# A change to a kernel

A Trainium2 kernel in raw Bass. Each change is traced through the code before it is run; then its result is given, and at the end why.

## The inputs

From the reference program:

~~~python
kernel_name = 'mk_flamingo_gated_d1_seqx_r4_2eb7bf'
~~~

The reference program's inputs, by name, type and shape:

~~~text
x: float32 [16, 256, 512]
ctx_2048: float32 [16, 256, 512]
g_xattn: float32 [1]
g_ffn: float32 [1]
L0_xattn_Wq: float32 [512, 2048]
L0_xattn_Wk: float32 [512, 2048]
L0_xattn_Wv: float32 [512, 2048]
L0_xattn_Wo: float32 [2048, 512]
L0_ffn_w_gate: float32 [2048, 512]
L0_ffn_w_up: float32 [2048, 512]
L0_ffn_w_down: float32 [512, 2048]
L0_ffn_ln_weight: float32 [2048]
~~~

## The kernel

This version passes the check below. Parts that the changes do not touch are left out, as marked.

~~~python
from contextlib import ExitStack
import numpy as np
import concourse.bass as bass
from concourse import mybir
F32 = mybir.dt.float32
F16 = mybir.dt.float16
BF16 = mybir.dt.bfloat16
I32 = mybir.dt.int32
U32 = mybir.dt.uint32
ALU = mybir.AluOpType
ACT = mybir.ActivationFunctionType
AX = mybir.AxisListType
ALL_MAX = bass.bass_isa.ReduceOp.max
ALL_ADD = bass.bass_isa.ReduceOp.add
P = 128
HI, LO = 0, 1
PAIRS = ((HI, HI), (HI, LO), (LO, HI))
LN_EPS, QUANT_EPS, RMS_EPS = 1e-5, 1e-5, 1e-6
QP = 127.0
MAGIC = 1.5 * 2.0 ** 23
EXP_BITS = 0x7F800000
TOP = 14
LN_SCALE = 2.0 ** 11
PROJ_SCALE = 2.0 ** -24
V_SCALE = 2.0 ** -19
# ... lines 26 to 32 stand in the diff
    NH = HD_ALL // HD
    NT = S // P
    KT = D // P
    Q = 4
# ... lines 37 to 53 stand in the diff
        xcT = sb("xcT", [P, 2, 2, 2, KT, S], F16)
        xraw = sb("xraw", [P, NT, D], F32)
        craw = sb("craw", [P, NT, D], F32)
        resid = sb("resid", [P, NT, D], F32)
        split = sb("split", [P, NT, 2, D], F16)
        QK = sb("QK", [P, 2, 2, 2 * S], F16)
        Pf = sb("Pf", [P, 2, NT, S], F32)
        Ps = sb("Ps", [P, 2, 2, NT, S], F16)
        PT = sb("PT", [P, 2, NT, S], F16)
        ident = sb("ident", [P, P], F16)
# ... lines 64 to 68 left out
        gsb = sb("gsb", [P, 2], F32)
        kqk = sb("kqk", [P, 2], F32)
        cmax = sb("cmax", [P, 4], F32)
        bscl = sb("bscl", [P, 8], F32)
# ... lines 73 to 81 left out
        ps = [ctx.enter_context(nc.psum_tensor(f"ps{i}", [P, 512], F32)) for i in range(8)]
        QKp, Sp, PTp, Op, MISC = ps[0:2], ps[2:4], ps[4], ps[5], ps[6:8]
        PTp16 = PTp[:, :].bitcast(F16)
        w_in = {n: [sem(f"w_in_{n}{c}") for c in range(4)] for n in "vkq"}
        wo_in = [sem(f"wo_in{slot}") for slot in range(2)]
        wpart_done, wsq_done, wtot_done = sem("wpart_done"), sem("wsq_done"), sem("wtot_done")
# ... lines 88 to 91 left out
        gate_in, gate_tanh, konst_a, konst_done = sem("gate_in"), sem("gate_tanh"), sem("konst_a"), sem("konst_done")
        ident_zero, ident_done, power_done = sem("ident_zero"), sem("ident_done"), sem("power_done")
        x_in, c_in, resid_in, x1_out = sem("x_in"), sem("c_in"), sem("resid_in"), sem("x1_out")
# ... lines 95 to 99 left out
        qk_done, qk_hi, qk_lo = sem("qk_done"), sem("qk_hi"), sem("qk_lo")
        v_done, v_hi, v_lo = sem("v_done"), sem("v_hi"), sem("v_lo")
        s_done, mx_done, nb_done, exp_done = sem("s_done"), sem("mx_done"), sem("nb_done"), sem("exp_done")
        ssc_done, rinv_done, p_hi, p_lo = sem("ssc_done"), sem("rinv_done"), sem("p_hi"), sem("p_lo")
        pt_done, pt_out, pv_done, o_hi, o_lo = (sem(n) for n in ("pt_done", "pt_out", "pv_done", "o_hi", "o_lo"))
        y_done, y_out = sem("y_done"), sem("y_out")
        dve_passed, pool_passed = sem("dve_passed"), sem("pool_passed")
# ... lines 107 to 109 left out
        x1_tiles = x1.rearrange("b (t p) d -> b p t d", p=P)
        w_dram = {n: w.rearrange("(t p) n -> p t n", p=P) for n, w in (("k", wk), ("q", wq), ("v", wv))}
        wo_dram = wo.rearrange("(h p) n -> p h n", p=P)
        ORDER = "vkqo"
        CHUNKS, CW = 4, KT * 512
# ... lines 115 to 126 left out
        def wait(e, s, v):
            if not isinstance(v, int) or v > 0:
                e.wait_ge(s, v)
# ... lines 130 to 150 left out
        NALL = NB * NH
# ... lines 152 to 156 left out
        def _(sp):
# ... lines 158 to 168 left out
            def store_x1(b):
                wait(sp, y_out, NT * (b + 1))
                sp.dma_start(x1_tiles[b], resid[:, :, :]).then_inc(x1_out, 16)
            def load_weight(n):
                for c in range(CHUNKS):
                    if n == "q":
                        sp.wait_ge(whi_done, c + 1)
                        sp.wait_ge(wlo_done, c + 1)
                    sp.dma_start(staged(n, c), w_dram[n][:, :, c * 512:(c + 1) * 512]).then_inc(w_in[n][c], 16)
            load_x(0)
            load_c(0)
            sp.dma_start(gsb[:, 0:1], gate.rearrange("(a n) -> a n", a=1).to_broadcast([P, 1])).then_inc(gate_in, 16)
# ... lines 181 to 183 left out
            for s in range(2 * CHUNKS):
                if 2 <= s < 6:
                    sp.wait_ge(wsq_done, CHUNKS + s - 1)
                elif s >= 6:
                    sp.wait_ge(wo_lo, s - 5)
                c = s % CHUNKS
                sp.dma_start(wo_slot(s).rearrange("p (h n) -> p h n", h=Q), wo_dram[:, c * Q:(c + 1) * Q, :]).then_inc(wo_in[s % 2], 16)
# ... lines 191 to 196 left out
            with sp.Fori(1, NB - 2) as b:
                load_x(b + 2)
                load_c(b + 2)
                store_x1(b - 1)
                load_resid(b)
# ... lines 202 to 212 stand in the diff
            nc.gpsimd.affine_select(out=ident[:, :], in_=ident[:, :], compare_op=ALU.not_equal, fill=1.0, base=0,
                                    pattern=[[-1, P]], channel_multiplier=1).then_inc(ident_done, 1)
            pool.wait_ge(power_done, 2)
# ... lines 216 to 219 left out
            def split_x_low(b):
                for t in range(NT):
                    wait(pool, split_hi, 2 * NT * b + t + 1)
                    nc.gpsimd.tensor_tensor(split[:, t, LO, :], xraw[:, t, :], split[:, t, HI, :], ALU.subtract).then_inc(split_lo, 1)
            def ctxt_max(b):
                wait(pool, cexp_done, b)
                wait_apart(pool, cmax_done, b + 1, pool_passed)
                nc.gpsimd.partition_all_reduce(cmax[:, 1:2], cmax[:, 0:1], P, ALL_MAX).then_inc(call_done, 1)
            def weight_bound(j):
                pool.wait_ge(wmax_done, j + 1)
                if ORDER[j] in "kq":
                    nc.gpsimd.partition_all_reduce(wall[:, j:j + 1], wmax[:, j:j + 1], P, ALL_MAX).then_inc(wall_done, 1)
                else:
                    nc.gpsimd.partition_all_reduce(wmax[:, j:j + 1], wmax[:, j:j + 1], P, ALL_ADD).then_inc(wtot_done, 1)
                    pool.wait_ge(wtot_done, j // 3 + 1)
                    nc.gpsimd.tensor_tensor(wall[:, j:j + 1], wmax[:, j:j + 1], power[:, 1:2], ALU.pow).then_inc(wall_done, 1)
            def wo_low(c):
                pool.wait_ge(wo_hi, c + 1)
                nc.gpsimd.tensor_tensor(wo_split(LO, c), wo_slot(c), wo_split(HI, c), ALU.subtract).then_inc(wo_lo, 1)
# ... lines 239 to 253 left out
            wo_low(2)
            x_rstd(2)
            wo_low(3)
# ... lines 257 to 262 stand in the diff
                for t in range(NT):
                    wait(act, xn_done, NT * b + t + 1)
                    wait(act, turned, 2 * NT * b - NT + t + 1)
                    nc.scalar.activation(split[:, t, HI, :], xraw[:, t, :], ACT.Copy).then_inc(split_hi, 1)
            def split_c(b):
                for t in range(NT):
                    wait(act, cscl_done, b + 1)
                    wait(act, turned, 2 * NT * b + t + 1)
                    nc.scalar.activation(split[:, t, HI, :], craw[:, t, :], ACT.Copy, scale=cmax[:, 3:4]).then_inc(split_hi, 1)
            def v_unit(u, group):
                for t in range(NT):
                    wait(act, v_done, NT * u + t + 1)
                    nc.scalar.activation(V[:, HI, t, bass.ds(group * 512, 512)], MISC[t][:, :], ACT.Copy,
                                         scale=V_SCALE).then_inc(v_hi, 1)
            def weight_squares(j, c, junk, junk_free):
                n = ORDER[j]
# ... lines 279 to 285 left out
                nc.scalar.activation(junk, src, ACT.Square, accum_out=wpart[:, j, c:c + 1]).then_inc(wsq_done, 1)
            def split_weight(j, c):
                act.wait_ge(wscl_done, j + 1)
                if j == 2:
                    act.wait_ge(wlo_done, 2 * CHUNKS)
                nc.scalar.activation(split_of(ORDER[j], HI, c), staged(ORDER[j], c), ACT.Copy, scale=wscl[:, j:j + 1]).then_inc(whi_done, 1)
# ... lines 292 to 319 left out
            def softmax(n, i):
                wait(act, nb_done, n + 1)
                wait(act, p_lo, n - 1)
                for t in range(NT):
                    last = nc.scalar.activation(Pf[:, i % 2, t, :], Sp[i % 2][:, t * S:(t + 1) * S], ACT.Exp,
                                                bias=nb_[:, i % 2, t:t + 1], scale=bscl[:, 0:1],
                                                accum_out=ssum[:, i % 2, t:t + 1])
# ... lines 327 to 335 left out
            def o_high(n, h):
                wait(act, pv_done, n + 1)
                nc.scalar.activation(OT[:, bass.ds(h, 1), HI, :].rearrange("p a q -> p (a q)"), Op[:, 0:S], ACT.Copy,
                                     scale=1.0 / PROB_SCALE).then_inc(o_hi, 1)
            def head_step(n, b, k, i, first_quad, with_v):
                live = lambda lag: not first_quad or i >= lag
                quad0 = isinstance(k, int)
                last_batch = isinstance(b, int) and b == NB - 1
                if i > 0:
                    qk_high(n - 1, i - 1)
                if live(4):
                    if i == 0 and not quad0:
                        wait(act, y_done, NT * b)
                        if isinstance(b, int) and b == 0:
                            act.wait_ge(wo_lo, CHUNKS)
# ... lines 351 to 355 left out
                if quad0 and i == 3 and not last_batch:
# ... lines 357 to 359 left out
                if i == 3:
                    qk_high(n, i)
                    if with_v:
                        v_unit(b * NQ + k + 3, 3 if quad0 else k - 1)
                if first_quad and i == 1:
                    split_wo(0)
                    split_wo(1)
                if first_quad and i == 2:
# ... lines 368 to 373 stand in the diff
                    o_high(n - 4, NH - 4 + lag)
                    if lag < 2:
                        softmax(n - 2, n % 2)
# ... lines 377 to 382 stand in the diff
                wait(dve, x_in, 16 * (b + 1))
                for t in range(NT):
                    nc.vector.bn_stats(bn[:, t, :], xraw[:, t, :]).then_inc(bn_done, 1)
                for t in range(NT):
                    wait_apart(dve, bn_done, NT * b + t + 1, dve_passed)
# ... lines 388 to 391 left out
            def norm_x(b):
# ... lines 393 to 395 left out
                for t in range(NT):
                    wait(dve, rs_done, NT * b + t + 1)
                    nc.vector.tensor_scalar(xraw[:, t, :], xraw[:, t, :], mv[:, t, 0:1], rstd[:, t, 1:2],
                                            ALU.subtract, ALU.mult).then_inc(xn_done, 1)
            def power_of_two(src, clipped, exp2, scl, sems, count, floor=TINY):
                all_done, clip_done, e_done, s_done_ = sems
                wait(dve, all_done, count)
                nc.vector.tensor_scalar_max(clipped, src, floor).then_inc(clip_done, 1)
                wait(dve, clip_done, count)
                nc.vector.tensor_scalar(exp2.bitcast(I32), clipped.bitcast(I32), EXP_BITS, None, ALU.bitwise_and).then_inc(e_done, 1)
                wait(dve, e_done, count)
                nc.vector.tensor_scalar(scl.bitcast(I32), exp2.bitcast(I32), -1.0, float((254 + TOP) << 23),
                                        ALU.mult, ALU.add).then_inc(s_done_, 1)
            def ctxt_max(b):
                wait(dve, c_in, 16 * (b + 1))
                nc.vector.tensor_reduce(cmax[:, 0:1], craw[:, :, :], AX.XY, ALU.max, apply_absolute_value=True).then_inc(cmax_done, 1)
# ... lines 412 to 441 left out
            def weight_max(j, c):
                n = ORDER[j]
                dve.wait_ge(w_in[n][c], 16)
                nc.vector.tensor_reduce(wpart[:, j, c:c + 1], w_f32[STAGE[n]][:, c * CW:(c + 1) * CW], AX.X, ALU.max,
                                        apply_absolute_value=True).then_inc(wpart_done, 1)
            def weight_scale(j):
                by_max = ORDER[j] in "kq"
                if by_max:
                    dve.wait_ge(wpart_done, j * CHUNKS)
                else:
                    dve.wait_ge(wsq_done, (j // 3 + 1) * CHUNKS)
                nc.vector.tensor_reduce(wmax[:, j:j + 1], wpart[:, j, :], AX.X, ALU.max if by_max else ALU.add).then_inc(wmax_done, 1)
                power_of_two(wall[:, j:j + 1], bscl[:, 7:8], wexp[:, j:j + 1], wscl[:, j:j + 1],
                             (wall_done, wclip_done, wexp_done, wscl_done), j + 1, TINY if by_max else NORM_FLOOR)
# ... lines 456 to 493 left out
            def row_max(n, i):
                wait(dve, s_done, n + 1)
                nc.vector.tensor_reduce(mx[:, i % 2, :], Sp[i % 2][:, :].rearrange("p (t k) -> p t k", t=NT), AX.X, ALU.max).then_inc(mx_done, 1)
                wait(dve, mx_done, n + 1)
                nc.vector.tensor_scalar(nb_[:, i % 2, :], mx[:, i % 2, :], bscl[:, 1:2], None, ALU.mult).then_inc(nb_done, 1)
            def probabilities(n, i):
# ... lines 500 to 502 left out
                nc.vector.reciprocal(rinv[:, i % 2, :], ssc[:, i % 2, :]).then_inc(rinv_done, 1)
                wait(dve, rinv_done, n + 1)
                wait(dve, pt_done, n - 1)
                for t in range(NT):
                    last = nc.vector.tensor_scalar(Ps[:, i % 2, HI, t, :], Pf[:, i % 2, t, :], rinv[:, i % 2, t:t + 1], None, ALU.mult)
                last.then_inc(p_hi, 1)
                wait(dve, p_hi, n + 1)
                for t in range(NT):
                    last = nc.vector.scalar_tensor_tensor(Ps[:, i % 2, LO, t, :], Pf[:, i % 2, t, :], rinv[:, i % 2, t:t + 1],
                                                          Ps[:, i % 2, HI, t, :], ALU.mult, ALU.subtract)
                last.then_inc(p_lo, 1)
            def qk_low(n, i):
                wait(dve, qk_hi, n + 1)
                nc.vector.scalar_tensor_tensor(QK[:, i % 2, LO, :], QKp[i % 2][:, :], PROJ_SCALE, QK[:, i % 2, HI, :],
                                               ALU.mult, ALU.subtract).then_inc(qk_lo, 1)
            def o_low(n, h):
# ... lines 519 to 530 stand in the diff
                second = not (isinstance(b, int) and b >= NB - 2)
                last_batch = isinstance(b, int) and b == NB - 1
                if i > 0:
                    qk_low(n - 1, i - 1)
# ... lines 535 to 538 left out
                if live(1):
                    if quad0 and i == 1:
# ... lines 541 to 543 left out
                if first_quad:
                    if i == 0:
                        weight_scale(3)
# ... lines 547 to 559 left out
                if quad0 and i == 3:
# ... lines 561 to 572 left out
                    wait(dve, y_out, NT * b)
                    nc.vector.tensor_copy(bscl[:, 2:3], bscl[:, 5:6]).then_inc(oscl_done, 1)
                    if not last_batch:
# ... lines 576 to 578 left out
                if i == 3:
                    qk_low(n, i)
                    if with_v:
                        v_low(b * NQ + k + 3, 3 if quad0 else k - 1)
            def finish():
                for lag in range(LAG + 1):
                    n = NALL + lag
                    o_low(n - 4, NH - 4 + lag)
                    if lag < 2:
# ... lines 588 to 595 stand in the diff
                wait(pe, split_lo, 2 * NT * b + which * NT + t + 1)
                wait(pe, split_hi, 2 * NT * b + which * NT + t + 1)
                wait(pe, tenant[0], tenant[1] + t + 1)
                out = MISC[t][:, :].bitcast(F16)
                for part in (HI, LO):
                    for kt in range(KT):
                        last = nc.tensor.transpose(out[:, (part * KT + kt) * P:(part * KT + kt + 1) * P],
                                                   split[:, t, part, kt * P:(kt + 1) * P], ident[:, :])
                last.then_inc(turned, 1)
            def project(n, b, h, i, side):
                w = w_view["qk"[side]]
                par = b % 2
                for kt in range(KT):
# ... lines 609 to 615 left out
            def v_tiles(u, b, group, tenant):
                par = b % 2
                for t in range(NT):
# ... lines 619 to 626 left out
                    last.then_inc(v_done, 1)
# ... lines 628 to 652 left out
            def output(b, tenant):
                pe.wait_ge(wo_lo, CHUNKS)
                wait(pe, o_lo, NH * (b + 1))
                for t in range(NT):
                    wait(pe, tenant[0], tenant[1] + t + 1)
                    for h in range(NH):
                        for po, pw in PAIRS:
                            last = nc.tensor.matmul(MISC[t][:, :], OT[:, h, po, t * P:(t + 1) * P], wo_view[:, pw, h, :],
                                                    start=(h == 0 and (po, pw) == PAIRS[0]), stop=(h == NH - 1 and (po, pw) == PAIRS[-1]))
                    last.then_inc(y_done, 1)
# ... lines 663 to 670 left out
            def head_step(n, b, k, i, first_quad, with_v):
                live = lambda lag: not first_quad or i >= lag
                quad0 = isinstance(k, int)
                last_batch = isinstance(b, int) and b == NB - 1
# ... lines 675 to 685 left out
                if quad0 and i == 3:
# ... lines 687 to 691 left out
                    project(n, b, h, i, 1).then_inc(qk_done, 1)
                    if not last_batch:
                        turn(b + 1, 1, 1, tenant)
                else:
                    project(n, b, h, i, 1).then_inc(qk_done, 1)
                if live(3):
                    values(n - 3, back(k, i, 3))
                if quad0 and i == 1 and not last_batch:
                    for t in range(NT):
                        turn(b + 1, 0, t, (v_lo, NT * (b * NQ + 2)))
                if i == 3 and with_v:
                    u = b * NQ + k + 3
                    if quad0:
                        v_tiles(u, b, 3, tenant if last_batch else (turned_out, 2 * NT * (b + 1) + NT))
# ... lines 706 to 708 left out
            def finish():
                for lag in range(LAG):
                    n = NALL + lag
                    turn_probs(n - 3, (n - 3) % 2)
                    if lag < 1:
                        scores(n - 1, (n - 1) % 2)
# ... lines 715 to 723 stand in the diff
    NC = I // CH
    GROUP = 8
    XS = 6
    assert (KD, NC, KI) == (4, 4, 16) and TILES % 2 == 0
    with ExitStack() as ctx:
        def sb(name, shape, dt):
# ... lines 730 to 741 stand in the diff
        xq = sb("xq", [P, 2, D], BF16)
# ... lines 743 to 778 stand in the diff
        def wait_apart(e, s, v, passed):
            wait(e, s, v)
            e.sem_inc(passed, 1)
        def wait(e, s, v):
            if not isinstance(v, int) or v > 0:
                e.wait_ge(s, v)
# ... lines 785 to 796 left out
        def weight_dst(j, g):
            if j < 2:
                return (wgT, wuT)[j][:, :, g * 2 * P:(g + 1) * 2 * P]
            return wdT[:, 2 * g:2 * g + 2, :]
# ... lines 801 to 803 left out
        def _(sp):
            def load(t):
                wait(sp, stored, 16 * (t - XS + 1))
                sp.dma_start(x1t[:, bass.ds(t % XS, 1), :].rearrange("p a d -> p (a d)"), x1_tiles[bass.ds(t, 1)].rearrange("a p d -> p (a d)")).then_inc(x1_in, 16)
# ... lines 808 to 822 stand in the diff
            with sp.Fori(TILES - XS, TILES) as t:
                store(t)
            sp.wait_ge(stored, 16 * TILES)
        @block.gpsimd
        def _(pool):
            nc.gpsimd.memset(ident[:, :], 0.0).then_inc(ident_zero, 1)
            nc.gpsimd.memset(cst[:, 0:1], MAGIC).then_inc(cst_done, 1)
            nc.gpsimd.memset(cst[:, 1:2], -0.5).then_inc(cst_done, 1)
            nc.gpsimd.memset(cst[:, 2:3], LN_EPS).then_inc(cst_done, 1)
            pool.wait_ge(ident_zero, 1)
# ... lines 833 to 841 stand in the diff
                wait(pool, xs_done["veps"], t + 1)
                nc.gpsimd.tensor_tensor(xst[:, i, 8:9], xst[:, i, 15:16], cst[:, 1:2], ALU.pow).then_inc(xs_done["rstd"], 1)
            def round_x(t, i):
                wait_apart(pool, xs_done["scale"], t + 1, pool_passed)
                nc.gpsimd.tensor_scalar(xc[:, i, :], xc[:, i, :], xst[:, i, 12:13], MAGIC, ALU.mult, ALU.add).then_inc(xs_done["round"], 1)
                wait(pool, x_turned, t - 1)
                wait_apart(pool, xs_done["round"], t + 1, pool_passed)
                nc.gpsimd.tensor_scalar(xq[:, i, :], xc[:, i, :], -MAGIC, None, ALU.add).then_inc(xs_done["int"], 1)
            def hidden_rstd(t, i):
                wait(pool, hs_done["veps"], t + 1)
                nc.gpsimd.tensor_tensor(hst[:, i, 10:11], hst[:, i, 9:10], cst[:, 1:2], ALU.pow).then_inc(hs_done["rstd"], 1)
            def weighted(t, i, c):
# ... lines 854 to 857 left out
                nc.gpsimd.tensor_tensor(z[:, i, c * CH:(c + 1) * CH], hf[:, c % 2, :], lnw[:, c * CH:(c + 1) * CH], ALU.mult).then_inc(z_done, 1)
            def step(t, i, has=(1, 1, 1, 1, 1)):
# ... lines 860 to 866 left out
                if now:
                    weighted(t, i, 1)
                    weighted(t, i, 2)
# ... lines 870 to 881 stand in the diff
        def _(act):
# ... lines 883 to 901 stand in the diff
            def square(t, i, c):
                n = NC * t + c
                wait(act, h_done, n + 1)
# ... lines 905 to 907 left out
                nc.scalar.activation(junk[:, c % 2, :], hf[:, c % 2, :], ACT.Square, accum_out=hst[:, i, 4 + c:5 + c]).then_inc(sq_done, 1)
            def hT_copy(t):
                wait(act, y_done, t)
# ... lines 911 to 916 left out
            def silu(t, i, c):
# ... lines 918 to 920 left out
                if c == 0:
                    wait(act, xs_done["dq"], 2 * t + 2)
                nc.scalar.activation(sg[:, c % 2, :], Gp[c % 2][:, :], ACT.Silu, scale=xdq[:, i, 0:1]).then_inc(silu_done, 1)
# ... lines 924 to 941 left out
                    silu(t, i, 3)
                    square(t, i, 2)
            xT_copy(0, 0)
# ... lines 945 to 973 stand in the diff
                    nc.vector.tensor_copy(weight_dst(j, g), weight_src(g)).then_inc(wturned_dve, 1)
            def x_stats(t, i):
# ... lines 976 to 982 stand in the diff
                col = lambda a: xst[:, i, a:a + 1]
                slot = x1t[:, bass.ds(t % XS, 1), :].rearrange("p a d -> p (a d)")
                wait_apart(dve, S_["bn"], t + 1, dve_passed)
                nc.vector.bn_aggr(xst[:, i, 6:8], xst[:, i, 0:6]).then_inc(S_["mv"], 1)
                wait(dve, S_["mv"], t + 1)
                nc.vector.tensor_scalar(xc[:, i, :], slot, col(6), None, ALU.subtract).then_inc(S_["centred"], 1)
            def x_max(t, i):
                S_ = xs_done
                col = lambda a: xst[:, i, a:a + 1]
                wait(dve, S_["centred"], t + 1)
                nc.vector.tensor_reduce(col(9), xc[:, i, :], AX.X, ALU.max, apply_absolute_value=True).then_inc(S_["max"], 1)
            def x_scale(t, i):
                S_ = xs_done
                col = lambda a: xst[:, i, a:a + 1]
                wait(dve, S_["max"], t + 1)
                wait(dve, S_["rstd"], t + 1)
                nc.vector.tensor_scalar(col(10), col(9), col(8), QUANT_EPS, ALU.mult, ALU.max).then_inc(S_["clip"], 1)
                wait(dve, S_["clip"], t + 1)
                nc.vector.reciprocal(col(11), col(10)).then_inc(S_["inv"], 1)
                wait(dve, S_["inv"], t + 1)
                nc.vector.tensor_scalar(col(12), col(11), col(8), QP, ALU.mult, ALU.mult).then_inc(S_["scale"], 1)
            def x_dequant(t, i):
                wait(dve, silu_done, NC * (t - 1))
                wait(dve, xs_done["clip"], t + 1)
                for j in range(2):
                    nc.vector.tensor_scalar(xdq[:, i, j:j + 1], xst[:, i, 10:11], wst[:, j, 4:5], None, ALU.mult).then_inc(xs_done["dq"], 1)
            def hidden(t, i, c):
# ... lines 1010 to 1014 left out
                nc.vector.scalar_tensor_tensor(hf[:, c % 2, :], Up[c % 2][:, :], xdq[:, i, 1:2], sg[:, c % 2, :],
                                               ALU.mult, ALU.mult).then_inc(h_done, 1)
            def z_max(t, i, c):
                wait(dve, z_done, NC * t + c + 1)
                nc.vector.tensor_reduce(hst[:, i, c:c + 1], z[:, i, c * CH:(c + 1) * CH], AX.X, ALU.max, apply_absolute_value=True).then_inc(hs_done["max"], 1)
            def h_sum(t, i):
                S_ = hs_done
                col = lambda a: hst[:, i, a:a + 1]
                wait(dve, sq_done, NC * (t + 1))
                nc.vector.tensor_reduce(col(8), hst[:, i, 4:8], AX.X, ALU.add).then_inc(S_["sum"], 1)
                wait(dve, S_["sum"], t + 1)
                nc.vector.tensor_scalar(col(9), col(8), 1.0 / I, RMS_EPS, ALU.mult, ALU.add).then_inc(S_["veps"], 1)
            def h_max(t, i):
                S_ = hs_done
                wait(dve, S_["max"], NC * (t + 1))
                nc.vector.tensor_reduce(hst[:, i, 11:12], hst[:, i, 0:4], AX.X, ALU.max).then_inc(S_["allmax"], 1)
            def h_scale(t, i):
                S_ = hs_done
                col = lambda a: hst[:, i, a:a + 1]
                wait(dve, S_["allmax"], t + 1)
                wait(dve, S_["rstd"], t + 1)
# ... lines 1036 to 1042 stand in the diff
                wait(dve, hs_done["round"], t + 1)
                wait(dve, h_turned, 2 * (t - 1))
                for half in range(2):
                    cols = slice(half * I // 2, (half + 1) * I // 2)
                    nc.vector.tensor_scalar(hq[:, i, cols], z[:, i, cols], -MAGIC, None, ALU.add).then_inc(hs_done["int"], 1)
            def result(t, i):
                slot = x1t[:, bass.ds(t % XS, 1), :].rearrange("p a d -> p (a d)")
                wait(dve, y_done, t + 1)
                nc.vector.scalar_tensor_tensor(slot, Yp[:, :], hst[:, i, 15:16], slot, ALU.mult, ALU.add).then_inc(y_out, 1)
            def step(t, i, has=(1, 1, 1, 1, 1)):
# ... lines 1053 to 1081 left out
                if now:
                    hidden(t, i, 3)
                if last:
# ... lines 1085 to 1115 stand in the diff
                        pe.wait_ge(wturned_act if g % 2 else wturned_dve, (n - 4) // 2 + 1)
                    dst = ps[g % 4][:, :].bitcast(BF16)
                    for a in range(4):
                        for two in range(2):
                            if j < 2:
                                src, at = t_view[:, 2 * g + two, a * P:(a + 1) * P], a * 2 + two
                            else:
                                src, at = t_view[:, a, (2 * g + two) * P:(2 * g + two + 1) * P], two * 4 + a
                            last = nc.tensor.transpose(dst[:, at * P:(at + 1) * P], src, ident[:, :])
                    last.then_inc(wturned, 1)
            def turn_x(t, i):
                wait(pe, xs_done["int"], t + 1)
                wait(pe, xT_done, t)
                for k in range(KD):
# ... lines 1130 to 1148 left out
            def down(t):
                wait(pe, y_out, t)
# ... lines 1151 to 1153 left out
                last.then_inc(y_done, 1)
            turn_x(0, 0)
            pe.wait_ge(wturned_dve, 3 * GROUP // 2)
            pe.wait_ge(wturned_act, 3 * GROUP // 2)
# ... lines 1158 to 1170 left out
                if now:
                    gate_up(t, i, 3)
            run(pe, step)
# ... lines 1174 to 1181 stand in the diff
    import concourse.bacc as bacc
    from concourse.bass_utils import run_bass_kernel_spmd
    nc = bacc.Bacc("TRN2", target_bir_lowering=False, num_devices=1)
    arrays, args = {}, []
    for name in INPUTS:
        a = np.ascontiguousarray(inputs[name])
        arrays[f"in_{name}_dram"] = a
        args.append(nc.dram_tensor(f"in_{name}_dram", a.shape, mybir.dt.from_np(a.dtype), kind="ExternalInput").ap())
    out = nc.dram_tensor("out_0_dram", inputs["x"].shape, F32, kind="ExternalOutput").ap()
# ... lines 1191 to 1193 left out
~~~

## The check

Each version is built for the chip and then run in the instruction-level simulator with its race detector on. The run must end, and the outputs must be finite and agree with the reference within bounds. A version can fail by a data race, a semaphore race, a deadlock, NaN or inf, wrong values, a read of memory that it has not written, or a refusal by the build. The simulator fills memory that was never written with NaN and refuses most reads of bytes that still belong to an earlier tile.

## Change 1, to the kernel above

~~~diff
--- before.py
+++ after.py
@@ -26,7 +26,36 @@
 PROB_SCALE = 2.0 ** 14
 TINY = 1e-30
 NORM_FLOOR = 2.0 ** -50
-def attention(nc, x, ctxt, gate, wq, wk, wv, wo, x1):
+class Shared:
+    DOWN, UP, GATE = 2, 1, 0
+    ORDER = (DOWN, UP, GATE)
+    CHUNKS = 4
+    def __init__(self, nc, ctx, w_gate, w_up, w_down):
+        def sb(name, shape, dt):
+            return ctx.enter_context(nc.sbuf_tensor(name, shape, dt))
+        def sem(name):
+            return ctx.enter_context(nc.semaphore(name))
+        I, D = w_gate.shape
+        self.count = I * D
+        self.width = I * D // P
+        self.cw = self.width // self.CHUNKS
+        self.r = {n: sb(f"w_{n}", [P, 2, self.width], F16) for n in "kqvo"}
+        self.VO = sb("VO", [P, 2, self.width], F16)
+        full = lambda n: self.r[n][:, :, :].rearrange("p a n -> p (a n)").bitcast(F32)
+        self.nat = [full("v"), full("k"), full("q")]
+        self.tern = [self.VO[:, 0, :].bitcast(BF16), self.r["v"][:, 0, :].bitcast(BF16), self.r["v"][:, 1, :].bitcast(BF16)]
+        self.w_dram = [w.rearrange("(t p) n -> p t n", p=P) for w in (w_gate, w_up, w_down)]
+        self.magic = sb("magic", [P, 1], F32)
+        self.wabs = sb("wabs", [P, 3, self.CHUNKS], F32)
+        self.wst = sb("wst", [P, 3, 5], F32)
+        self.magic_done = sem("magic_done")
+        self.chunk_in = [sem(f"chunk_in{c}") for c in range(self.CHUNKS)]
+        self.abs_done = sem("abs_done")
+        self.nat_in = [None, sem("nat_in1"), sem("nat_in2")]
+        self.wpart_done, self.wtot_done, self.wmean_done, self.winv_done, self.wdq_done = (sem(n) for n in (
+            "fw_part", "fw_tot", "fw_mean", "fw_inv", "fw_dq"))
+        self.wround_done, self.wlow_done, self.tern_done = sem("wround_done"), sem("wlow_done"), sem("tern_done")
+def attention(nc, sh, x, ctxt, gate, wq, wk, wv, wo, x1):
     NB, S, D = x.shape
     HD_ALL = wq.shape[1]
     HD = P
@@ -37,17 +66,17 @@
     NQ = NH // Q
     LAG = 3
     SCALE = 1.0 / float(np.sqrt(HD))
-    assert (NT, KT, NQ, LAG) == (2, 4, 4, 3) and S == 256 and D == 512
+    assert (NT, KT, NQ, LAG) == (2, 4, 4, 3) and S == 256 and D == 512 and sh.width == KT * HD_ALL == 2 * NT * HD_ALL
     with ExitStack() as ctx:
         def sb(name, shape, dt):
             return ctx.enter_context(nc.sbuf_tensor(name, shape, dt))
         def sem(name):
             return ctx.enter_context(nc.semaphore(name))
-        w_sb = {n: sb(f"w_{n}", [P, 2, KT * HD_ALL], F16) for n in "kqvo"}
+        w_sb = sh.r
         w_view = {n: w_sb[n][:, :, :].rearrange("p a (t n) -> p a t n", t=KT) for n in "kqv"}
         wo_view = w_sb["o"][:, :, :].rearrange("p a (h n) -> p a h n", h=NH)
         w_f32 = {n: w_sb[n][:, :, :].rearrange("p a n -> p (a n)").bitcast(F32) for n in "kqvo"}
-        VO = sb("VO", [P, 2, 2 * NT * HD_ALL], F16)
+        VO = sh.VO
         V = VO[:, 0, :].rearrange("p (a t n) -> p a t n", a=2, t=NT)
         OT = VO[:, 1, :].rearrange("p (h a q) -> p h a q", h=NH, a=2)
         OT_f32 = VO[:, 1, :].bitcast(F32)
@@ -202,11 +231,23 @@
             for b in (NB - 2, NB - 1):
                 store_x1(b - 1)
                 load_resid(b)
+            sp.wait_ge(v_done, NT * NB * NQ)
+            for m in range(3 * sh.CHUNKS):
+                j, c = sh.ORDER[m // sh.CHUNKS], m % sh.CHUNKS
+                if m >= sh.CHUNKS:
+                    sp.wait_ge(sh.abs_done, m - sh.CHUNKS + 1)
+                rows = sh.w_dram[j].shape[1] // sh.CHUNKS
+                sp.dma_start(sh.nat[0][:, c * sh.cw:(c + 1) * sh.cw].rearrange("p (t n) -> p t n", t=rows),
+                             sh.w_dram[j][:, c * rows:(c + 1) * rows, :]).then_inc(sh.chunk_in[c], 16)
+            sp.wait_ge(qk_done, NALL)
+            for j in (sh.UP, sh.DOWN):
+                sp.dma_start(sh.nat[j].rearrange("p (t n) -> p t n", t=sh.w_dram[j].shape[1]), sh.w_dram[j]).then_inc(sh.nat_in[j], 16)
             store_x1(NB - 1)
             sp.wait_ge(x1_out, 16 * NB)
         @block.gpsimd
         def _(pool):
             nc.gpsimd.memset(ident[:, :], 0.0).then_inc(ident_zero, 1)
+            nc.gpsimd.memset(sh.magic[:, :], MAGIC).then_inc(sh.magic_done, 1)
             nc.gpsimd.memset(power[:, 0:1], -0.5).then_inc(power_done, 1)
             nc.gpsimd.memset(power[:, 1:2], 0.5).then_inc(power_done, 1)
             pool.wait_ge(ident_zero, 1)
@@ -257,6 +298,9 @@
             with pool.Fori(1, NB - 2) as b:
                 for_next(b, True)
             for_next(NB - 2, False)
+            for j in range(3):
+                pool.wait_ge(sh.wpart_done, j + 1)
+                nc.gpsimd.partition_all_reduce(sh.wst[:, j, 1:2], sh.wst[:, j, 0:1], P, ALL_ADD).then_inc(sh.wtot_done, 1)
         @block.scalar
         def _(act):
             def split_x(b):
@@ -368,6 +412,18 @@
                     split_wo(2)
                 if quad0 and i == 0 and not last_batch:
                     split_x(b + 1)
+                if last_batch and not quad0:
+                    sum_abs(k, i)
+            def sum_abs(k, i):
+                wait(act, sh.chunk_in[i], 16 * k)
+                wait(act, sh.abs_done, (k - 1) * sh.CHUNKS + i)
+                nc.scalar.activation(xraw[:, :, :].rearrange("p t d -> p (t d)").bitcast(BF16), sh.nat[0][:, i * sh.cw:(i + 1) * sh.cw],
+                                     ACT.Abs, accum_out=sh.wabs[:, bass.ds(k - 1, 1), i]).then_inc(sh.abs_done, 1)
+            def weight_round(j):
+                act.wait_ge(sh.winv_done, j + 1)
+                if sh.nat_in[j]:
+                    act.wait_ge(sh.nat_in[j], 16)
+                nc.scalar.activation(sh.nat[j], sh.nat[j], ACT.Identity, bias=sh.magic[:, :], scale=sh.wst[:, j, 3:4]).then_inc(sh.wround_done, 1)
             def finish():
                 for lag in range(LAG + 1):
                     n = NALL + lag
@@ -377,6 +433,9 @@
                     if lag < 3:
                         pt_copy(n - 3)
             run(act, head_step, finish)
+            act.wait_ge(sh.magic_done, 1)
+            for j in range(3):
+                weight_round(j)
         @block.vector
         def _(dve):
             def x_stats(b):
@@ -519,12 +578,14 @@
                 wait(dve, o_hi, n + 1)
                 at = lambda part: OT[:, bass.ds(h, 1), part, :].rearrange("p a q -> p (a q)")
                 nc.vector.scalar_tensor_tensor(at(LO), Op[:, 0:S], 1.0 / PROB_SCALE, at(HI), ALU.mult, ALU.subtract).then_inc(o_lo, 1)
+            def output_tile(b, t):
+                wait(dve, resid_in, 16 * (b + 1))
+                wait(dve, y_done, NT * b + t + 1)
+                nc.vector.scalar_tensor_tensor(resid[:, t, :], MISC[t][:, :], bscl[:, 2:3], resid[:, t, :],
+                                               ALU.mult, ALU.add).then_inc(y_out, 1)
             def output(b):
-                wait(dve, resid_in, 16 * (b + 1))
-                for t in range(NT):
-                    wait(dve, y_done, NT * b + t + 1)
-                    nc.vector.scalar_tensor_tensor(resid[:, t, :], MISC[t][:, :], bscl[:, 2:3], resid[:, t, :],
-                                                   ALU.mult, ALU.add).then_inc(y_out, 1)
+                for t in range(NT):
+                    output_tile(b, t)
             def head_step(n, b, k, i, first_quad, with_v):
                 live = lambda lag: not first_quad or i >= lag
                 quad0 = isinstance(k, int)
@@ -588,8 +649,30 @@
                         probabilities(n - 2, n % 2)
                     if lag < 1:
                         row_max(n - 1, (n - 1) % 2)
-                output(NB - 1)
+            def weight_scale_ffn(j):
+                wst = sh.wst
+                nc.vector.tensor_reduce(wst[:, j, 0:1], sh.wabs[:, sh.ORDER.index(j), :], AX.X, ALU.add).then_inc(sh.wpart_done, 1)
+                dve.wait_ge(sh.wtot_done, j + 1)
+                nc.vector.tensor_scalar(wst[:, j, 2:3], wst[:, j, 1:2], 1.0 / sh.count, QUANT_EPS, ALU.mult, ALU.max).then_inc(sh.wmean_done, 1)
+                dve.wait_ge(sh.wmean_done, j + 1)
+                nc.vector.reciprocal(wst[:, j, 3:4], wst[:, j, 2:3]).then_inc(sh.winv_done, 1)
+                nc.vector.tensor_scalar_mul(wst[:, j, 4:5], wst[:, j, 2:3], 1.0 / QP).then_inc(sh.wdq_done, 1)
+            def weight_ternary(j):
+                dve.wait_ge(sh.wround_done, j + 1)
+                if j == sh.GATE:
+                    dve.wait_ge(pv_done, NALL)
+                nc.vector.tensor_scalar(sh.tern[j], sh.nat[j], MAGIC, 1.0, ALU.subtract, ALU.min).then_inc(sh.wlow_done, 1)
+                dve.wait_ge(sh.wlow_done, j + 1)
+                nc.vector.tensor_scalar_max(sh.tern[j], sh.tern[j], -1.0).then_inc(sh.tern_done, 1)
             run(dve, head_step, finish)
+            dve.wait_ge(sh.abs_done, 3 * sh.CHUNKS)
+            for j in range(3):
+                weight_scale_ffn(j)
+            weight_ternary(sh.GATE)
+            output_tile(NB - 1, 0)
+            weight_ternary(sh.UP)
+            output_tile(NB - 1, 1)
+            weight_ternary(sh.DOWN)
         @block.tensor
         def _(pe):
             def turn(b, which, t, tenant):
@@ -715,9 +798,9 @@
                     values(n - 3, NH - 3 + lag)
                 output(NB - 1, (v_lo, NT * (NB * NQ - 1)))
             run(pe, head_step, finish)
-def feed_forward(nc, x1, gate, w_gate, w_up, w_down, ln_weight, out):
+def feed_forward(nc, sh, x1, gate, ln_weight, out):
     T, D = x1.shape
-    I = w_gate.shape[0]
+    I = ln_weight.shape[0]
     KD, KI = D // P, I // P
     TILES = T // P
     CH = 512
@@ -730,12 +813,9 @@
             return ctx.enter_context(nc.sbuf_tensor(name, shape, dt))
         def sem(name):
             return ctx.enter_context(nc.semaphore(name))
-        wT = [sb("wgT", [P, KD * I], BF16), sb("wuT", [P, KD * I], BF16), sb("wdT", [P, KI * D], BF16)]
-        wgT = wT[0][:, :].rearrange("p (k n) -> p k n", k=KD)
-        wuT = wT[1][:, :].rearrange("p (k n) -> p k n", k=KD)
-        wdT = wT[2][:, :].rearrange("p (k n) -> p k n", k=KI)
-        nat = sb("nat", [P, 2, KD * I], F32)
-        tern = sb("tern", [P, KD * I], BF16)
+        wgT = sh.r["o"][:, 0, :].bitcast(BF16).rearrange("p (k n) -> p k n", k=KD)
+        wuT = sh.r["o"][:, 1, :].bitcast(BF16).rearrange("p (k n) -> p k n", k=KD)
+        wdT = sh.VO[:, 1, :].bitcast(BF16).rearrange("p (k n) -> p k n", k=KI)
         lnw = sb("lnw", [P, I], F32)
         x1t = sb("x1t", [P, XS, D], F32)
         xc = sb("xc", [P, 2, D], F32)
@@ -743,36 +823,31 @@
         xT = sb("xT", [P, 2, KD, P], BF16)
         sg = sb("sg", [P, 2, CH], F32)
         hf = sb("hf", [P, 2, CH], F32)
-        z = sb("z", [P, 2, I], F32)
+        z = sh.r["k"][:, 0, :].bitcast(F32).rearrange("p (b n) -> p b n", b=2)
         junk = sb("junk", [P, 2, CH], BF16)
-        hq = sb("hq", [P, 2, I], BF16)
+        hq = sh.r["q"][:, 0, 0:2 * I].bitcast(BF16).rearrange("p (b n) -> p b n", b=2)
         hT = sb("hT", [P, KI, P], BF16)
         ident = sb("identb", [P, P], BF16)
         cst = sb("cst", [P, 3], F32)
         xdq = sb("xdq", [P, 2, 2], F32)
         gsb = sb("gsb2", [P, 2], F32)
-        wsum = sb("wsum", [P, 3, KI], F32)
-        wst = sb("wst", [P, 3, 5], F32)
+        wst = sh.wst
+        ydq = sb("ydq", [P, 1], F32)
         xst = sb("xst", [P, 2, 16], F32)
         hst = sb("hst", [P, 2, 24], F32)
         ps = [ctx.enter_context(nc.psum_tensor(f"fps{i}", [P, 512], F32)) for i in range(8)]
         Gp, Up, HTp, Yp, XTp = ps[0:2], ps[2:4], ps[4:6], ps[6], ps[7]
-        nat_in = [sem(f"nat_in{j}") for j in range(3)]
+        ydq_done = sem("ydq_done")
         lnw_in, gate_in, gate_tanh = sem("lnw_in"), sem("gate2_in"), sem("gate2_tanh")
         ident_zero, ident_done, cst_done = sem("identb_zero"), sem("identb_done"), sem("cst_done")
-        wsum_done, wpart_done, wtot_done, wmean_done, winv_done, wdq_done = (sem(n) for n in (
-            "wsum_done", "wpart_done", "wtot_done", "wmean_done", "winv_done", "wdq_done"))
-        wround_done, wlow_done, tern_done = sem("wround_done"), sem("wlow_done"), sem("tern_done")
         wturned, wturned_dve, wturned_act = sem("wturned"), sem("wturned_dve"), sem("wturned_act")
-        x1_in, dve_passed, pool_passed = sem("x1_in"), sem("dve_passed2"), sem("pool_passed2")
+        x1_first, x1_in, dve_passed, pool_passed = sem("x1_first"), sem("x1_in"), sem("dve_passed2"), sem("pool_passed2")
         xs_done = {n: sem(f"x_{n}") for n in ("bn", "mv", "veps", "rstd", "centred", "max", "clip", "inv", "scale", "dq", "round", "int")}
         x_turned, xT_done = sem("x_turned"), sem("xT_done")
         g_done, u_done, silu_done, h_done, sq_done, z_done = (sem(n) for n in ("g_done", "u_done", "silu_done", "h_done", "sq_done", "z_done"))
         hs_done = {n: sem(f"h_{n}") for n in ("max", "sum", "veps", "rstd", "allmax", "clip", "inv", "scale", "dq", "round", "int")}
         h_turned, hT_done, y_done, y_out, stored = (sem(n) for n in ("h_turned", "hT_done", "fy_done", "fy_out", "stored"))
         block = ctx.enter_context(nc.Block())
-        w_dram = [w_gate.rearrange("(t p) n -> p t n", p=P), w_up.rearrange("(t p) n -> p t n", p=P),
-                  w_down.rearrange("(t p) n -> p t n", p=P)]
         NROW = [KI, KI, KD]
         x1_tiles = x1.rearrange("(t p) d -> t p d", p=P)
         out_tiles = out.rearrange("(t p) d -> t p d", p=P)
@@ -808,15 +883,10 @@
             def store(t):
                 wait(sp, y_out, t + 1)
                 sp.dma_start(out_tiles[bass.ds(t, 1)].rearrange("a p d -> p (a d)"), x1t[:, bass.ds(t % XS, 1), :].rearrange("p a d -> p (a d)")).then_inc(stored, 16)
-            for j in range(3):
-                if j == 2:
-                    sp.wait_ge(wlow_done, 1)
-                sp.dma_start(nat[:, j % 2, :].rearrange("p (t n) -> p t n", t=NROW[j]), w_dram[j]).then_inc(nat_in[j], 16)
-                if j == 0:
-                    sp.dma_start(gsb[:, 0:1], gate.rearrange("(a n) -> a n", a=1).to_broadcast([P, 1])).then_inc(gate_in, 16)
-                    sp.dma_start(lnw[:, :], ln_weight.rearrange("(a n) -> a n", a=1).to_broadcast([P, I])).then_inc(lnw_in, 16)
-                    for t in range(XS):
-                        load(t)
+            for first, tiles in ((x1_first, slice(0, 2)), (x1_in, slice(2, XS))):
+                sp.dma_start(x1t[:, tiles, :], x1_tiles[tiles].rearrange("t p d -> p t d")).then_inc(first, 16)
+            sp.dma_start(gsb[:, 0:1], gate.rearrange("(a n) -> a n", a=1).to_broadcast([P, 1])).then_inc(gate_in, 16)
+            sp.dma_start(lnw[:, :], ln_weight.rearrange("(a n) -> a n", a=1).to_broadcast([P, I])).then_inc(lnw_in, 16)
             with sp.Fori(XS, TILES) as t:
                 store(t - XS)
                 load(t)
@@ -833,9 +903,6 @@
             nc.gpsimd.affine_select(out=ident[:, :], in_=ident[:, :], compare_op=ALU.not_equal, fill=1.0, base=0,
                                     pattern=[[-1, P]], channel_multiplier=1).then_inc(ident_done, 1)
             pool.wait_ge(cst_done, 3)
-            def weight_sum(j):
-                pool.wait_ge(wpart_done, j + 1)
-                nc.gpsimd.partition_all_reduce(wst[:, j, 1:2], wst[:, j, 0:1], P, ALL_ADD).then_inc(wtot_done, 1)
             def quant_x(t, i):
                 wait(pool, xs_done["mv"], t + 1)
                 nc.gpsimd.tensor_tensor(xst[:, i, 15:16], xst[:, i, 7:8], cst[:, 2:3], ALU.add).then_inc(xs_done["veps"], 1)
@@ -870,12 +937,9 @@
                     weighted(t, i, 3)
                 if x2:
                     round_x(t + 2, i)
-            weight_sum(0)
-            weight_sum(1)
             for t in range(2):
                 quant_x(t, t)
                 round_x(t, t)
-            weight_sum(2)
             pool.wait_ge(lnw_in, 16)
             run(pool, step)
         @block.scalar
@@ -883,19 +947,12 @@
             act.wait_ge(gate_in, 16)
             nc.scalar.activation(gsb[:, 1:2], gsb[:, 0:1], ACT.Tanh).then_inc(gate_tanh, 1)
             act.wait_ge(cst_done, 3)
-            def weight_round(j):
-                act.wait_ge(winv_done, j + 1)
-                nc.scalar.activation(nat[:, j % 2, :], nat[:, j % 2, :], ACT.Identity, bias=cst[:, 0:1], scale=wst[:, j, 3:4]).then_inc(wround_done, 1)
             def weight_out(j):
                 for g in range(1, GROUP, 2):
                     act.wait_ge(wturned, GROUP * j + g + 1)
                     nc.scalar.activation(weight_dst(j, g), weight_src(g), ACT.Copy).then_inc(wturned_act, 1)
-            weight_round(0)
-            weight_round(1)
-            weight_out(0)
-            weight_round(2)
-            weight_out(1)
-            weight_out(2)
+            for j in range(3):
+                weight_out(j)
             def hidden_round(t, i):
                 wait(act, hs_done["scale"], t + 1)
                 nc.scalar.activation(z[:, i, :], z[:, i, :], ACT.Identity, bias=cst[:, 0:1], scale=hst[:, i, 14:15]).then_inc(hs_done["round"], 1)
@@ -945,29 +1002,6 @@
             run(act, step)
         @block.vector
         def _(dve):
-            def weight_stats(j):
-                dve.wait_ge(nat_in[j], 16)
-                nc.vector.tensor_reduce(wsum[:, j, :], nat[:, j % 2, :].rearrange("p (a n) -> p a n", a=KI), AX.X, ALU.add,
-                                        apply_absolute_value=True).then_inc(wsum_done, 1)
-                dve.wait_ge(wsum_done, j + 1)
-                nc.vector.tensor_reduce(wst[:, j, 0:1], wsum[:, j, :], AX.X, ALU.add).then_inc(wpart_done, 1)
-            def weight_scale(j):
-                dve.wait_ge(wtot_done, j + 1)
-                nc.vector.tensor_scalar(wst[:, j, 2:3], wst[:, j, 1:2], 1.0 / (I * D), QUANT_EPS, ALU.mult, ALU.max).then_inc(wmean_done, 1)
-                dve.wait_ge(wmean_done, j + 1)
-                nc.vector.reciprocal(wst[:, j, 3:4], wst[:, j, 2:3]).then_inc(winv_done, 1)
-                if j == 2:
-                    dve.wait_ge(gate_tanh, 1)
-                    nc.vector.tensor_scalar(wst[:, j, 4:5], wst[:, j, 2:3], gsb[:, 1:2], 1.0 / QP, ALU.mult, ALU.mult).then_inc(wdq_done, 1)
-                else:
-                    nc.vector.tensor_scalar_mul(wst[:, j, 4:5], wst[:, j, 2:3], 1.0 / QP).then_inc(wdq_done, 1)
-            def weight_ternary(j):
-                dve.wait_ge(wround_done, j + 1)
-                if j:
-                    dve.wait_ge(wturned, GROUP * j)
-                nc.vector.tensor_scalar(tern[:, :], nat[:, j % 2, :], MAGIC, 1.0, ALU.subtract, ALU.min).then_inc(wlow_done, 1)
-                dve.wait_ge(wlow_done, j + 1)
-                nc.vector.tensor_scalar_max(tern[:, :], tern[:, :], -1.0).then_inc(tern_done, 1)
             def weight_out(j):
                 for g in range(0, GROUP, 2):
                     dve.wait_ge(wturned, GROUP * j + g + 1)
@@ -976,7 +1010,12 @@
                 S_ = xs_done
                 col = lambda a: xst[:, i, a:a + 1]
                 slot = x1t[:, bass.ds(t % XS, 1), :].rearrange("p a d -> p (a d)")
-                wait(dve, x1_in, 16 * (t + 1))
+                if isinstance(t, int) and t < 2:
+                    dve.wait_ge(x1_first, 16)
+                elif isinstance(t, int) and t < XS:
+                    dve.wait_ge(x1_in, 16)
+                else:
+                    wait(dve, x1_in, 16 * (t - XS + 2))
                 nc.vector.bn_stats(xst[:, i, 0:6], slot).then_inc(S_["bn"], 1)
             def x_centre(t, i):
                 S_ = xs_done
@@ -1036,7 +1075,7 @@
                 nc.vector.tensor_scalar(col(12), col(11), col(10), QUANT_EPS, ALU.mult, ALU.max).then_inc(S_["clip"], 1)
                 wait(dve, S_["clip"], t + 1)
                 nc.vector.reciprocal(col(13), col(12)).then_inc(S_["inv"], 1)
-                nc.vector.tensor_scalar(col(15), col(12), wst[:, 2, 4:5], None, ALU.mult).then_inc(S_["dq"], 1)
+                nc.vector.tensor_scalar(col(15), col(12), ydq[:, :], None, ALU.mult).then_inc(S_["dq"], 1)
                 wait(dve, S_["inv"], t + 1)
                 nc.vector.tensor_scalar(col(14), col(13), col(10), QP, ALU.mult, ALU.mult).then_inc(S_["scale"], 1)
             def hidden_int(t, i):
@@ -1085,31 +1124,25 @@
                     hidden_int(t - 1, 1 - i)
                 if now:
                     z_max(t, i, 2)
-            for j in range(2):
-                weight_stats(j)
-                weight_scale(j)
-            weight_ternary(0)
-            dve.wait_ge(wdq_done, 2)
             for t in range(2):
                 x_stats(t, t)
                 x_centre(t, t)
+            weight_out(0)
+            for t in range(2):
                 x_max(t, t)
                 x_scale(t, t)
             x_dequant(0, 0)
-            weight_out(0)
-            weight_ternary(1)
-            weight_stats(2)
-            weight_scale(2)
+            dve.wait_ge(gate_tanh, 1)
+            nc.vector.tensor_scalar(ydq[:, :], wst[:, 2, 4:5], gsb[:, 1:2], None, ALU.mult).then_inc(ydq_done, 1)
             weight_out(1)
-            weight_ternary(2)
             weight_out(2)
+            dve.wait_ge(ydq_done, 1)
             run(dve, step)
         @block.tensor
         def _(pe):
             pe.wait_ge(ident_done, 1)
             for j in range(3):
-                pe.wait_ge(tern_done, j + 1)
-                t_view = tern[:, :].rearrange("p (t n) -> p t n", t=NROW[j])
+                t_view = sh.tern[j].rearrange("p (t n) -> p t n", t=NROW[j])
                 for g in range(GROUP):
                     n = GROUP * j + g
                     if n >= 4:
@@ -1174,8 +1207,10 @@
 def program(nc, x, ctxt, g_xattn, g_ffn, wq, wk, wv, wo, w_gate, w_up, w_down, ln_weight, out):
     NB, S, D = x.shape
     x1 = nc.dram_tensor("x1", (NB, S, D), F32, kind="Internal").ap()
-    attention(nc, x, ctxt, g_xattn, wq, wk, wv, wo, x1)
-    feed_forward(nc, x1.rearrange("b s d -> (b s) d"), g_ffn, w_gate, w_up, w_down, ln_weight, out.rearrange("b s d -> (b s) d"))
+    with ExitStack() as ctx:
+        sh = Shared(nc, ctx, w_gate, w_up, w_down)
+        attention(nc, sh, x, ctxt, g_xattn, wq, wk, wv, wo, x1)
+        feed_forward(nc, sh, x1.rearrange("b s d -> (b s) d"), g_ffn, ln_weight, out.rearrange("b s d -> (b s) d"))
 INPUTS = ["x", "ctx_2048", "g_xattn", "g_ffn", "L0_xattn_Wq", "L0_xattn_Wk", "L0_xattn_Wv", "L0_xattn_Wo",
           "L0_ffn_w_gate", "L0_ffn_w_up", "L0_ffn_w_down", "L0_ffn_ln_weight"]
 def kernel(**inputs):
~~~

### Trace

1. The hunks in order.
- New class `Shared`: owns `w_k/q/v/o`, `VO`, `magic`, `wabs`, `wst`; aliases `nat` = full v, k, q as F32, `tern` = `VO[:,0]`, `r["v"][:,0]`, `r["v"][:,1]` as BF16; new semaphores.
- Attention takes `w_sb`, `VO` from `sh`.
- SP: 12 chunk loads into `nat[0]` (`chunk_in`, `abs_done`, `v_done`), two whole loads into `nat[1]`, `nat[2]` (`qk_done`, `nat_in`).
- Pool: `magic` memset; three all-reduces on `wst`.
- ACT: `sum_abs` (junk into `xraw`, accumulator into `wabs`), `weight_round`.
- DVE: `output_tile`, `weight_scale_ffn`, `weight_ternary`, new tail.
- Feed-forward: `wgT/wuT` on `r["o"]`, `wdT` on `VO[:,1]`, `z` on `r["k"]`, `hq` on `r["q"]`, `ydq`; first `x1` loads merged (`x1_first`, `x1_in`); weight preparation removed; PE reads `sh.tern[j]`.
- `program` builds `Shared`.

2. Shapes. KD=4, KI=16 give D=512, I=2048, `count`=1048576, `width`=8192, `cw`=2048. NH=16, HD_ALL=2048, KT·HD_ALL=8192, so the assert holds. `nat[j]` is 2·8192 F16 = 8192 F32. Gate and up: `w_dram` is [128,16,512], rows=4, chunk 4·512=2048. Down: [128,4,2048], rows=1, chunk 2048. The junk view of `xraw` is 2·512 F32 = 2048 BF16, equal to `cw`. `z` is 4096 F32 = 2×2048; `hq` is 4096 BF16 = 2×2048. All agree.

3. Space. The five shared tensors are 160 KiB and existed in attention already; growth there is 4+48+60 bytes. Feed-forward: 160 + lnw 8 + x1t 12 + xc 4 + xq 2 + xT 2 + sg 4 + hf 4 + junk 2 + hT 4 = 202 KiB = 206848 B. Adding identb 256, cst 12, xdq 16, gsb 8, ydq 4, xst 128, hst 192, shared 112 gives 207576 B, against about 208 KiB = 212992 B usable by the Trainium skill's "SBUF — State Buffer". It fits with about 5 KB left. The attention total cannot be formed, lines 64 to 68 and 73 to 81 being left out.

4. Chunk loads against PE's use of `w_v`. `sp.wait_ge(v_done, NT * NB * NQ)`: units u = 0 to NB·4−1 each add NT, so the final value is 8·NB. Does the last unit come before ACT needs chunk 0? `u = b * NQ + k + 3` at i=3 in the last batch: k=0 gives u = 4·NB−1, the last unit. So `v_done` is complete after quad 0, and `sum_abs` starts at k=1. SP reaches this wait after `store_x1(NB-2)`, which needs `y_out` = NT·(NB−1), raised by batch NB−2's output early in the last batch. No cycle forms.

5. Chunk counts. m=0..3: j=DOWN, `chunk_in[c]`=16; m=4..7: UP, wait `abs_done` ≥ 1..4, value 32; m=8..11: GATE, wait 5..8, value 48. ACT (k,i): k=1,i=0 waits 16, `abs_done` ≥0; k=2,i=1 waits `chunk_in[1]` ≥32, `abs_done` ≥5; k=3,i=3 waits 48 and 11. Load m=5 into chunk 1 waits 2, the increment of (k=1,i=1), its reader. Each `chunk_in[c]` has one DMA in flight because the next waits on the reader. Slot k−1 holds ORDER[k−1]; `ORDER.index(j)` gives 2 for GATE, loaded last, so `nat[0]` ends as gate. This needs k=1,2,3 to be run with i=0..3 and `quad0` false; `run` is left out.

6. Junk into `xraw`. Last writers and readers: `load_x`, `bn_stats`, `norm_x`, `split_x`, Pool's `split_x_low` for batch NB−1. These are done for batch b+1 by the end of batch b, since `split_x(b + 1)` has `not last_batch`. PE's `turn` waits `split_lo`, which follows Pool's read, and `split_hi`; `v_done` comes later from PE; the chunk DMA follows it; ACT waits `chunk_in`. The chain orders all of them before the first junk write. Successive junk writes are ordered by `wait(act, sh.abs_done, ...)`.

7. Accumulator operand. `sh.wabs[:, bass.ds(k - 1, 1), i]` is [128,1] F32 in SBUF. Not `quad0` means k is a loop value, so the address is register-held. The passing code gives ACT register offsets on main outputs only. Whether an accumulator output accepts one, and whether Abs takes it, the Trainium skill does not say beyond stating that the accumulator works with any table; this stays open.

8. Whole loads into k and q. `sp.wait_ge(qk_done, NALL)` follows the last `project`, the final PE read of both. SP passes it after m=11's wait on `abs_done` ≥8, raised at k=2,i=3. `nat_in[1]`, `nat_in[2]` have one DMA each. `store_x1(NB - 1)` follows and waits `y_out`, which depends on nothing later in SP.

9. Scale chain. `dve.wait_ge(sh.abs_done, 12)` precedes the reduces of `wabs`, all 12 entries written. Per j: reduce → `wpart_done` → Pool all-reduce → `wtot_done` → mean → `wmean_done` wait → reciprocal and multiply, both reading column 2, writing columns 3 and 4. ACT's `weight_round(j)` waits `winv_done` j+1, `nat_in[j]` for j=1,2, and `magic_done`. For j=0 its own 12 reads are covered through `abs_done` → DVE → `winv_done`. Pool reaches its loop after `for_next(NB - 2, False)`, which needs nothing from the tail.

10. Ternary writes. GATE writes `VO[:,0]` = V: `dve.wait_ge(pv_done, NALL)` covers PE's reads; earlier ACT and DVE writes to V precede those reads. It reads `nat[0]` after `wround_done` ≥1. UP writes `r["v"][:,0]`, the first half of `nat[0]`: does it overtake GATE's read? `dve.wait_ge(sh.wlow_done, 1)` already passed, and that increment sits on the reading instruction. DOWN writes the second half under the same wait. ACT's write of `nat[0]` is covered by `wround_done`. Values −1, 0, 1 and integers below are exact enough for the clamp in BF16.

11. Tail order. PE's `output(NB - 1)` waits `o_lo`, all raised in DVE's `finish`, and `wo_lo`. `output_tile` waits `resid_in` and `y_done`; `y_out` reaches NT·NB after tile 1, releasing the store. PE touches OT (`VO[:,1]`) and `w_o` while DVE writes `VO[:,0]`: disjoint bytes. ACT's `finish` needs only DVE's `finish`, so the tail cannot lock.

12. Across blocks. Removed waits include `tern_done` on PE, `wdq_done` on DVE, `wturned` in ternary (now separate buffers). Feed-forward reads `tern`, `wst`, and overwrites `w_o`, OT, `w_k`, `w_q` with no semaphore. `tern_done` and `wdq_done` are never waited on. Order rests on the boundary between the two `nc.Block()` scopes. That boundary must already be a full barrier: the attention tensors are released and their addresses reused by the second block's DMAs and memsets without any printed wait. The last ternary write must have completed there; the boundary's code is not printed.

13. `x1` loads. `x1_first` and `x1_in` get one DMA each at first. Tile 6: SP runs `store(0)`, then `load(6)` waits `stored` ≥16, giving `x1_in`=32; `x_stats(6)` waits 16·(6−6+2)=32. Can load 6 land before the merged load? `store(0)` waits `y_out` ≥1, after `x_stats(2)` in step 0 waited `x1_in` ≥16, if t is an integer there. If t were a loop value for t=3..5, the wait 16·(t−4) gives −16, 0, 16: negative for t=3. The peeling in `run` is left out. Load 7 and load 6 sharing `x1_in`: load 7 waits `stored` ≥32, after `result(1)`; the spacing between loads is unchanged by this diff.

14. `ydq`. Written after `gate_tanh`, read in `h_scale` after `dve.wait_ge(ydq_done, 1)`. Value mean·(1/127)·tanh equals the former product. `weight_out(0)` moved earlier needs only PE's transposes and ACT's copies; Pool's `round_x(0)` waits `scale`, which comes after it without blocking PE's weight turns.

15. Weighing. No printed line gives a certain fault. Open points: the register-held accumulator address (build refusal), the loop start in `run` for `x_stats` (semaphore race), and the block boundary (data race). The riskiest printed new access is `tern[UP]` written over `nat[0]`, closed by `dve.wait_ge(sh.wlow_done, j + 1)` for GATE. The forecast is a pass.

Verdict before the run: it passes the check (chance of passing: 62 in 100).

### Result

The version passed the check.

## Why change 1 passed

A near version failed with a semaphore race:

~~~text
SemaphoreRace: DVE (I-7923) waits for semaphore $205 x1_in >= 16, which can be met by SP (I-7253) (incremented it to 16) and also by SP (I-7259) (incremented it to 80): on hardware the wait may pass after either.
~~~

From that version to this one:

~~~diff
--- before.py
+++ after.py
@@ -842,5 +842,5 @@
         ident_zero, ident_done, cst_done = sem("identb_zero"), sem("identb_done"), sem("cst_done")
         wturned, wturned_dve, wturned_act = sem("wturned"), sem("wturned_dve"), sem("wturned_act")
-        x1_in, dve_passed, pool_passed = sem("x1_in"), sem("dve_passed2"), sem("pool_passed2")
+        x1_first, x1_in, dve_passed, pool_passed = sem("x1_first"), sem("x1_in"), sem("dve_passed2"), sem("pool_passed2")
         xs_done = {n: sem(f"x_{n}") for n in ("bn", "mv", "veps", "rstd", "centred", "max", "clip", "inv", "scale", "dq", "round", "int")}
         x_turned, xT_done = sem("x_turned"), sem("xT_done")
@@ -884,10 +884,8 @@
                 wait(sp, y_out, t + 1)
                 sp.dma_start(out_tiles[bass.ds(t, 1)].rearrange("a p d -> p (a d)"), x1t[:, bass.ds(t % XS, 1), :].rearrange("p a d -> p (a d)")).then_inc(stored, 16)
-            for t in range(2):
-                load(t)
+            for first, tiles in ((x1_first, slice(0, 2)), (x1_in, slice(2, XS))):
+                sp.dma_start(x1t[:, tiles, :], x1_tiles[tiles].rearrange("t p d -> p t d")).then_inc(first, 16)
             sp.dma_start(gsb[:, 0:1], gate.rearrange("(a n) -> a n", a=1).to_broadcast([P, 1])).then_inc(gate_in, 16)
             sp.dma_start(lnw[:, :], ln_weight.rearrange("(a n) -> a n", a=1).to_broadcast([P, I])).then_inc(lnw_in, 16)
-            for t in range(2, XS):
-                load(t)
             with sp.Fori(XS, TILES) as t:
                 store(t - XS)
@@ -1013,5 +1011,10 @@
                 col = lambda a: xst[:, i, a:a + 1]
                 slot = x1t[:, bass.ds(t % XS, 1), :].rearrange("p a d -> p (a d)")
-                wait(dve, x1_in, 16 * (t + 1))
+                if isinstance(t, int) and t < 2:
+                    dve.wait_ge(x1_first, 16)
+                elif isinstance(t, int) and t < XS:
+                    dve.wait_ge(x1_in, 16)
+                else:
+                    wait(dve, x1_in, 16 * (t - XS + 2))
                 nc.vector.bn_stats(xst[:, i, 0:6], slot).then_inc(S_["bn"], 1)
             def x_centre(t, i):
~~~

The most fragile place is the first loading of `x1` in `feed_forward`. In the near version six `load(t)` DMAs were issued with no wait between them (the `gsb` and `lnw` DMAs stood after the second), each with `.then_inc(x1_in, 16)`, and DVE waited `x1_in >= 16 * (t + 1)`. The message names that: the wait for 16 can be met by I-7253 (to 16) or by I-7259 (to 80, the fifth increment, likely `load(4)`). The rule comes from the message, and the Trainium skill's "DMA: Bandwidth & Descriptors" agrees: when DMAs in flight share a semaphore, a later one's completions can fill the count before the earlier one has landed.

This version loads tiles 0 and 1 in one DMA on `x1_first` and tiles 2 to 5 in one DMA on `x1_in`. `dve.wait_ge(x1_first, 16)` has a single source. The next increment of `x1_in` is `load(6)`, issued after `store(0)` and `wait(sp, stored, 16)`, and it raises the count to 32, the value of `16 * (t - XS + 2)` at t=6.

The kernel before the change also issued six loads on `x1_in` and passed. There DVE first waited on `nat_in[1]`, a DMA that SP issued after those loads; that is likely what satisfied the race detector (not run). The same skill page says completion is not FIFO per issuing engine: a later DMA's semaphore says nothing about the SDMA engines that it does not use.

The trace in hindsight. Step 13 decided it: one DMA each on `x1_first` and `x1_in`, and 32 for tile 6. Step 11 is wrong in two remarks: only the last four `o_lo` increments come in DVE's `finish`, the earlier ones in `head_step`, and ACT's `finish` also needs PE, since `o_high` waits `pv_done`. Its conclusion stands, as the run did not deadlock.

Steps 5, 12 and 13 rested on left-out lines (`run`, the block boundary). Step 13 also assumed `x_stats(2)` runs in step 0, before `result(0)`.

The pass settles three doubts for the build and the simulator: the accumulator address `bass.ds(k - 1, 1)` is accepted, the block boundary orders `tern` and `wst` without `tern_done` or `wdq_done`, and the waits of `x_stats` for tiles 2 to 5 raise no race. It also settles that attention fits in SBUF. None of this was run on a chip.

To carry over. When a change removes or reorders the waits that stood before the first reader of several back-to-back DMAs, check that each increment which a wait on a DMA semaphore does not count is ordered after that wait or after the increments that it counts. Where one is not, giving the group one DMA and its own semaphore is one cure; then recount the later thresholds.
